# A change to a kernel

A Trainium2 kernel in raw Bass. Each change is traced through the code before it is run; then its result is given, and at the end why.

## The inputs

From the reference program:

~~~python
kernel_name = 'mk_xattn_ffn_d2_seqx_r8_7f0c51'
~~~

The reference program's inputs, by name, type and shape:

~~~text
x: float32 [32, 128, 128]
ctx_1024: float32 [32, 77, 128]
mask_1x1xSxS2_ik0: int32 [1, 1, 128, 77]
L0_xattn_wq: float32 [1024, 128]
L0_xattn_wk: float32 [256, 128]
L0_xattn_wv: float32 [256, 128]
L0_xattn_wo: float32 [128, 1024]
L0_xattn_q_norm_w: float32 [64]
L0_xattn_k_norm_w: float32 [64]
L0_ffn_wg: float32 [8, 128]
L0_ffn_w1: float32 [8, 256, 128]
L0_ffn_w3: float32 [8, 256, 128]
L0_ffn_w2: float32 [8, 128, 256]
L1_xattn_w_q: float32 [128, 128]
L1_xattn_w_k: float32 [128, 128]
L1_xattn_w_v: float32 [128, 128]
L1_xattn_w_o: float32 [128, 128]
L1_ffn_wqkv: float32 [2, 128, 1536]
L1_ffn_q_scale: float32 [2, 64]
L1_ffn_k_scale: float32 [2, 64]
L1_ffn_wo: float32 [2, 512, 128]
L1_ffn_ln_g: float32 [2, 128]
L1_ffn_ln_b: float32 [2, 128]
L1_ffn_w1: float32 [2, 128, 682]
L1_ffn_b1: float32 [2, 682]
L1_ffn_w2: float32 [2, 341, 128]
L1_ffn_b2: float32 [2, 128]
~~~

## The kernel

This version passes the check below. Parts that the changes do not touch are left out, as marked.

~~~python
from contextlib import ExitStack
import numpy as np
import concourse.bass as bass
from concourse import mybir
F32 = mybir.dt.float32
F32R = mybir.dt.float32r
BF16 = mybir.dt.bfloat16
I32 = mybir.dt.int32
U32 = mybir.dt.uint32
ALU = mybir.AluOpType
ACT = mybir.ActivationFunctionType
AX = mybir.AxisListType
NB = 32
T = 128
D = 128
SK = 77
H0, HK0, DH0 = 16, 4, 64
NE, INTER = 8, 256
# ... lines 19 to 24 left out
GB = 4
# ... lines 26 to 31 left out
SEG = 2
NBS = NB // SEG
TB = NBS * T // 128
ROOM = NBS * T + 128
NT = TB * 2 + NE
YROWS = NT * 128
ZROWS = (NE * ROOM + 128 + 2047) // 2048 * 2048
class It:
    def __init__(self, i, phase, n, unroll, part):
        self.i, self.phase, self.n, self.unroll, self.part = i, phase, n, unroll, part
        self.static = type(i) is int
    def b(self, lag):
        if self.static and not 0 <= self.i - lag < self.n:
            return None
        return self.i - lag
    def m(self, lag, size):
        return (self.phase - lag) % size
    def seen(self, lag):
        return not self.static or self.i >= lag
    def upto(self, lag, base=0):
        last = min(self.i - lag, self.n - 1) if self.static else self.i - lag
        return last + base + 1
def pipeline(eng, n, lags, unroll, body, parts=None, between=None):
    assert lags % unroll == 0 and (n - lags) % unroll == 0
    ends = (parts or []) + [n]
    for i in range(lags):
        body(It(i, i % unroll, n, unroll, 0))
    for part, end in enumerate(ends):
        first = lags if part == 0 else ends[part - 1]
        assert (end - first) % unroll == 0
        if part > 0 and between is not None:
            between(part - 1)
        with eng.Fori(first, end - unroll + 1, unroll) as r:
            for u in range(unroll):
                body(It(r + u, u, n, unroll, part))
    for i in range(n, n + lags):
        body(It(i, i % unroll, n, unroll, len(ends) - 1))
    if between is not None:
        between(len(ends) - 1)
def past(b):
    return type(b) is not int or b >= 0
# ... lines 73 to 76 left out
def program(nc, out, x_in, ctx_in, mask_in, wq0_in, wkv0_in, wo0_in, nrm0_in, wg_in, w1e_in, w3e_in, w2e_in,
            l1_in, wqkv_in, qks_in, wol_in, lng_in, w1l_in, b1l_in, w2l_in,
            ident_in, band_in, rot_in, keyi_in, head_in):
    with ExitStack() as ctx:
# ... lines 81 to 84 left out
        def at(name, shape, dt=F32):
            size = 2 if dt == BF16 else 4
            for n in shape[1:]:
                size *= n
            t = nc.alloc_sbuf_tensor_at(name, shape, dt, offset=room[0])
            room[0] += (size + 31) // 32 * 32
            assert room[0] <= nc.sbuf_usable_end, name
            return t
        R = [ctx.enter_context(nc.psum_tensor(f"slot{i}", [128, 2, 512], F32)) for i in range(4)]
        def bank(k):
            return R[k // 2][:, k % 2, :]
        X = at("X", [128, NB, D])
# ... lines 97 to 100 left out
        ident = at("ident", [128, 128])
# ... lines 102 to 109 left out
        keyi = at("keyi", [128, GB, NE])
# ... lines 111 to 114 left out
        expert = at("expert", [128, NE])
        region = at("region", [128, NE])
        steps = at("steps", [128, NBS])
# ... lines 118 to 124 stand in the diff
        r_["id"] = at("r_id", [128, NB, 2])
        r_["oh"] = at("r_oh", [128, 4, 2, NE])
        r_["M"] = at("r_M", [128, 4, NE], BF16)
        r_["Ms"] = at("r_Ms", [128, SEG, NE], BF16)
        r_["red"] = at("r_red", [128, NE])
# ... lines 130 to 136 stand in the diff
        r_["dn"] = at("r_dn", [128, NB])
        h_ = {}
        h_["gt"] = at("h_gt", [128, NE, NBS])
# ... lines 140 to 142 left out
        h_["ge"] = at("h_ge", [128, NT, NE])
        h_["et"] = at("h_et", [128, NT])
        h_["gn"] = at("h_gn", [128, NT, NE])
        h_["st"] = at("h_st", [128, NT])
        h_["of"] = at("h_of", [128, NT])
        h_["ba"] = at("h_ba", [128, NT])
        table = {}
        h_["dx"] = at("h_dx", [128, SEG, NE])
        h_["eq"] = at("h_eq", [128, 2 * NBS, NE])
        h_["sh"] = at("h_sh", [128, 2 * NBS])
        for n in ("expert", "read"):
            table[n] = at("t_" + n, [128, SEG * NT], I32)
# ... lines 155 to 163 left out
        stage = at("stage", [128, 2, 2048])
# ... lines 165 to 219 left out
        c_ = {}
# ... lines 221 to 257 left out
        f["xn"] = at("f_xn", [128, GB, 128])
# ... lines 259 to 263 left out
        xs = [nc.dram_tensor(f"routed{h}", (ZROWS, D), F32, kind="Internal").ap() for h in range(SEG)]
        ys = nc.dram_tensor("answers", (SEG * YROWS, D), F32, kind="Internal").ap()
        made = {}
        def S(name):
            if name not in made:
                made[name] = sem(name)
            return made[name]
        def load(e):
            def laid(dst, src, done):
                names = "abcd"[:len(dst.shape) - 1]
                e.dma_start(dst[:].rearrange(f"p {' '.join(names)} -> p ({' '.join(names)})"), src).then_inc(S(done), 16)
            half = NB // 2 * D
            e.dma_start(stage[:, 0, 0:1024], wq0_in).then_inc(S("stage0_in"), 16)
            e.dma_start(stage[:, 1, 0:512], wkv0_in).then_inc(S("stage1_in"), 16)
            e.dma_start(X[:, 0:NB // 2, :], x_in[:, 0:half].rearrange("p (b d) -> p b d", d=D)).then_inc(S("x0_in"), 16)
            for dst, src in ((ident, ident_in), (band, band_in), (mask, mask_in), (nrm0, nrm0_in), (wg, wg_in)):
                laid(dst, src, "const_in")
            laid(ctx_sb, ctx_in, "ctx_in")
            e.dma_start(X[:, NB // 2:NB, :], x_in[:, half:2 * half].rearrange("p (b d) -> p b d", d=D)).then_inc(S("x1_in"), 16)
            for dst, src in ((wo0, wo0_in), (head, head_in), (keyi, keyi_in), (l1, l1_in), (wol, wol_in), (w2l, w2l_in),
                             (lng, lng_in), (b1l, b1l_in), (rot, rot_in), (qks, qks_in), (w2e, w2e_in)):
# ... lines 285 to 295 stand in the diff
        def split_act(e):
            for n, (dst, w) in enumerate(((wq0[0][:], 1024), (wkv0[0][:], 512))):
                e.wait_ge(S(f"stage{n}_in"), 16)
                e.activation(dst, stage[:, n, 0:w], ACT.Copy).then_inc(S("high"), 1)
            e.wait_ge(S("const_in"), 16 * N_CONST)
            e.activation(identb[:], ident[:], ACT.Copy).then_inc(S("high"), 1)
# ... lines 302 to 305 left out
        def staged_experts(n):
            return stage[:, n, :].rearrange("p (a b) -> p a b", b=INTER)
        def split_expert_act(e, n):
            e.wait_ge(S(f"stage{n}_in"), 32)
            e.activation(half_of_experts(w13[0], n), staged_experts(n), ACT.Copy).then_inc(S("high"), 1)
        def split_expert_dve(e, n):
            e.wait_ge(S("high"), 7 + n + 1)
            e.tensor_tensor(half_of_experts(w13[1], n), staged_experts(n), half_of_experts(w13[0], n).bitcast(F32),
                            ALU.subtract).then_inc(S("split"), 1)
        def split_dve(e):
# ... lines 316 to 322 left out
            for n, ((hi, lo), w) in enumerate(((wq0, 1024), (wkv0, 512))):
                e.wait_ge(S("high"), n + 1)
                e.tensor_tensor(lo[:], stage[:, n, 0:w], hi[:].bitcast(F32), ALU.subtract).then_inc(S("split"), 1)
# ... lines 326 to 334 left out
        def first_stats(e, n):
            b = n * ST
            e.wait_ge(S(f"x{2 * b // NB}_in"), 16)
            for u in range(ST):
                e.bn_stats(st[:, u, :], X[:, b + u, :]).then_inc(S("stat0"), 1)
# ... lines 340 to 367 left out
        A_PART = 24
        def a_tensor(e):
            e.wait_ge(S("split"), 2)
            e.wait_ge(S("const"), 4)
            e.wait_ge(S("counted"), 9)
            def logits(b):
                e.wait_ge(S("r_v"), count(b, 2, 4))
                e.matmul(R[1][:, 1, 128:128 + NE], r_["xT"][:], wg[:], start=True, stop=True).then_inc(S("r_p"), 1)
            def body(it):
                b = it.b(2)
                if b is not None:
# ... lines 379 to 384 left out
                    for c in range(8):
                        mm = e.transpose(R[1][:, c // 4, 128 * (c % 4):128 * (c % 4) + 128],
                                         a["q"][:, 128 * c:128 * c + 128], ident[:])
                    mm.then_inc(S("a_qT"), 1)
                b = it.b(1)
                if b is not None:
# ... lines 391 to 393 left out
                    if it.static:
# ... lines 395 to 406 left out
                if b is not None:
                    for half, slot in ((0, 2), (1, 3)):
# ... lines 409 to 415 left out
                        for c in range(8):
                            h = 8 * half + 4 * (c // 4) + 2 * (c % 2) + c // 2 % 2
                            mm = e.transpose(R[slot][0:SK, c // 4, 128 * (c % 4):128 * (c % 4) + 128], a["p"][:, h, :], ident[:])
# ... lines 419 to 426 left out
                b5 = it.b(5)
                if b5 is not None:
                    if it.seen(2):
                        e.wait_ge(S("a_qTe"), it.upto(2))
# ... lines 431 to 437 stand in the diff
                    e.wait_ge(S("a_kTe"), count(b))
                    for half, slot in ((0, 2), (1, 3)):
# ... lines 440 to 445 left out
                        if half == 1 and b5 is not None:
                            logits(b5)
# ... lines 448 to 452 left out
                if b5 is not None:
                    if b is None:
                        logits(b5)
                    if it.m(5, 4) == 3:
                        e.wait_ge(S("r_M"), count(b5))
                        e.wait_ge(S("r_Ms"), count(b5))
                        e.wait_ge(S("r_v"), count(b5, 4, 4))
                        e.matmul(R[1][:, 1, 160:192], upper[:], r_["M"][:].rearrange("p a b -> p (a b)"), start=True, stop=False)
                        for j in range(GB):
                            for k in range(j):
                                e.matmul(R[1][:, 1, 160 + NE * j:168 + NE * j], onesb[:], r_["M"][:, k, :], start=False, stop=False)
                            mm = e.matmul(R[1][:, 1, 160 + NE * j:168 + NE * j], onesb[:], r_["Ms"][:, it.part, :],
                                          start=False, stop=(j == GB - 1))
                        mm.then_inc(S("r_pf"), 4)
                b = it.b(3)
                if b is not None:
                    if b5 is not None:
                        e.wait_ge(S("r_v"), count(b5, 4, 4))
                        if it.m(5, 4) == 3:
                            e.wait_ge(S("r_ps"), count(b5))
                    if it.seen(1):
                        e.wait_ge(S("ac_v"), it.upto(1))
                    if it.static:
# ... lines 476 to 492 left out
                if b is not None:
                    e.wait_ge(S("ac_xn"), count(b))
                    e.transpose(R[0][:, 1, 384:512], a["xn"][:, it.m(0, 2), :], ident[:]).then_inc(S("ac_xTp"), 1)
                b = it.b(1)
                if b is not None:
                    e.wait_ge(S("a_k"), count(b, 3, 3))
                    for c in range(4):
                        mm = e.transpose(R[0][:, 1, SK * c:SK * c + SK],
                                         a["kn"][0:SK, c, :, :].rearrange("p a b -> p (a b)"), ident[0:SK, 0:SK])
                    mm.then_inc(S("a_pj"), 1)
                b = it.b(4)
                if b is not None:
                    if it.seen(1):
                        e.wait_ge(S("a_ev"), nth(it.upto(1), 3, 3))
                    if it.static:
# ... lines 508 to 513 left out
                if it.static and it.i == 3:
                    e.wait_ge(S("late_in"), 16 * N_LATE)
            def totals(h):
                e.wait_ge(S("ac_oTe"), (A_PART - 3 if h == 0 else NB))
# ... lines 518 to 524 stand in the diff
                if b is not None:
                    e.wait_ge(S("a_qT"), count(b))
                    e.activation(a["qT"][:].rearrange("p (a c) t -> p a (c t)", a=2), R[1][:], ACT.Copy).then_inc(S("a_qTe"), 1)
                b = it.b(1)
                if b is not None:
                    e.wait_ge(S("a_pj"), count(b, 1, 3))
                    if past(b - 1):
# ... lines 532 to 539 left out
                if b is not None:
                    e.wait_ge(S("a_pj"), count(b, 2, 3))
                    if past(b - 1):
# ... lines 543 to 545 left out
                    if past(b - 1):
# ... lines 547 to 561 left out
                if it.static and 2 <= it.i <= 3:
                    split_expert_act(e, it.i - 2)
            pipeline(e, NB, 8, 4, body, [A_PART])
# ... lines 565 to 575 left out
        def layernorm(e, src, dst, b, m):
            return e.tensor_scalar(dst[:, m:m + 1, :], rows(src, b), mv[:, bass.ds(b, 1), 0:1].rearrange("p a b -> p (a b)"),
                                   rs[:, bass.ds(b, 1)], ALU.subtract, ALU.mult)
        def a_vector(e):
            e.wait_ge(S("rs"), 1)
            def largest(b, it, half, slot):
                s = R[slot][:, :, 0:4 * SK].rearrange("p a (j k) -> p a j k", k=SK)
                h = slice(8 * half, 8 * half + 8)
                e.wait_ge(S(("ac_Sa", "ac_Sb")[half]), count(b))
                e.tensor_reduce(a["mx"][:, h], s, AX.X, ALU.max, negate=True).then_inc(S(("ac_mxa", "ac_mxb")[half]), 1)
                e.wait_ge(S("a_rq"), count(b))
                e.wait_ge(S(("ac_mxa", "ac_mxb")[half]), count(b))
                e.tensor_tensor(a["nm"][:, h], a["mx"][:, h], a["rq"][:, it.m(2, 2), h], ALU.mult)\
                    .then_inc(S(("a_nma", "a_nmb")[half]), 1)
            def step(b, n):
                return (b - 3) * 8 + 4 * n
            def chosen(b):
                e.wait_ge(S("r_v"), count(b, 4, 4))
                e.tensor_copy(r_["id"][:, bass.ds(b - 3, GB), :], r_["ix"][:, :, 0:2]).then_inc(S("r_g"), 4)
                e.tensor_tensor(r_["dl"][:, bass.ds(b - 3, GB)], r_["mx"][:, :, 1], r_["mx"][:, :, 0], ALU.subtract)\
                    .then_inc(S("r_dl"), 4)
                e.wait_ge(S("r_g"), step(b, 1))
                e.tensor_tensor(r_["oh"][:].rearrange("p a b k -> p (a b) k"),
                                r_["id"][:, bass.ds(b - 3, GB), :].rearrange("p a b -> p (a b)").unsqueeze(2).to_broadcast([128, 2 * GB, NE]),
# ... lines 600 to 606 stand in the diff
                e.tensor_reduce(r_["red"][:], r_["M"][:].rearrange("p a b -> p b a"), AX.X, ALU.add).then_inc(S("r_g"), 4)
                e.wait_ge(S("r_ps"), count(b))
                for k in range(2):
                    i = e.tensor_tensor(r_["t"][:, :, k, :], r_["oh"][:, :, k, :], r_["pf"][:], ALU.mult)
                i.then_inc(S("r_g"), 4)
                e.wait_ge(S("r_g"), step(b, 3))
                e.tensor_tensor(r_["Ms"][:, h, :], r_["Ms"][:, h, :], r_["red"][:], ALU.add).then_inc(S("r_Ms"), 4)
# ... lines 614 to 620 stand in the diff
                e.wait_ge(S("r_n"), h + 1)
                e.tensor_tensor(w["gt"][:], R[1][:, 1, 192:192 + NE].unsqueeze(2).to_broadcast([128, NE, NBS]),
                                steps[:].unsqueeze(1).to_broadcast([128, NE, NBS]), ALU.is_gt).then_inc(S("r_nr"), 1)
                e.wait_ge(S("r_nr"), h + 1)
                e.tensor_reduce(w["nt"][:], w["gt"][:], AX.X, ALU.add).then_inc(S("h_"), 1)
# ... lines 626 to 628 left out
                e.tensor_reduce(w["cu"][:], w["cm"][:], AX.X, ALU.add).then_inc(S("h_"), 1)
                e.wait_ge(S("h_"), 9 * h + 3)
                e.tensor_tensor(w["ge"][:], tile[:].unsqueeze(2).to_broadcast([128, NT, NE]),
                                w["cu"][:].unsqueeze(1).to_broadcast([128, NT, NE]), ALU.is_ge).then_inc(S("h_"), 1)
                e.wait_ge(S("h_"), 9 * h + 4)
                e.tensor_reduce(w["et"][:], w["ge"][:], AX.X, ALU.add).then_inc(S("h_"), 1)
                e.tensor_tensor(w["gn"][:], w["ge"][:], w["nt"][:].unsqueeze(1).to_broadcast([128, NT, NE]), ALU.mult).then_inc(S("h_"), 1)
                e.wait_ge(S("h_"), 9 * h + 6)
                e.tensor_reduce(w["st"][:], w["gn"][:], AX.X, ALU.add).then_inc(S("h_"), 1)
                e.tensor_scalar(table["expert"][:, n], w["et"][:], float(NE - 1), None, ALU.min).then_inc(S("r_tab"), 1)
# ... lines 639 to 646 left out
                e.tensor_scalar(table["read"][:, n], w["ba"][:], float(NE * ROOM), None, ALU.min).then_inc(S("r_tab"), 1)
# ... lines 648 to 651 left out
            def answers(h):
                w = h_
                b = slice(NBS * h, NBS * h + NBS)
                flat2 = lambda t: t[:, b, :].rearrange("p a b -> p (a b)")
                e.wait_ge(S("h_dx"), 2 * h + 2)
                e.tensor_tensor(w["eq"][:], flat2(r_["id"]).unsqueeze(2).to_broadcast([128, 2 * NBS, NE]),
                                expert[:].unsqueeze(1).to_broadcast([128, 2 * NBS, NE]), ALU.is_equal).then_inc(S("r_w"), 1)
                e.wait_ge(S("r_w"), 4 * h + 1)
                e.tensor_tensor(w["eq"][:], w["eq"][:], w["dx"][:, h, :].unsqueeze(1).to_broadcast([128, 2 * NBS, NE]), ALU.mult)\
                    .then_inc(S("r_w"), 1)
                e.wait_ge(S("r_w"), 4 * h + 2)
                e.tensor_reduce(w["sh"][:], w["eq"][:], AX.X, ALU.add).then_inc(S("r_w"), 1)
                e.wait_ge(S("r_w"), 4 * h + 3)
                e.scalar_tensor_tensor(out=flat2(r_["pos"]), in0=w["sh"][:], scalar=float(h * YROWS), in1=flat2(r_["pr"]),
                                       op0=ALU.add, op1=ALU.add).then_inc(S("r_w"), 1)
            def sums(b, half):
                h = slice(8 * half, 8 * half + 8)
                e.wait_ge(S(("ac_expa", "ac_expb")[half]), count(b))
                e.tensor_reduce(a["sum"][:, h], a["p"][:, h, :], AX.X, ALU.add).then_inc(S("a_sum"), 1)
                e.wait_ge(S("a_sum"), count(b, 1 + 2 * half, 4))
                e.reciprocal(a["rc"][:, h], a["sum"][:, h]).then_inc(S("a_sum"), 1)
            def body(it):
                b = it.b(0)
                if b is not None:
                    layernorm(e, X, a["xn"], b, it.m(0, 2)).then_inc(S("ac_xn"), 1)
                b5 = it.b(5)
# ... lines 678 to 687 stand in the diff
                    e.tensor_copy(a["pT"][0:SK, 8:16, :].rearrange("p (a c) t -> p a (c t)", a=2), R[3][0:SK, :, :])\
                        .then_inc(S("ac_pTb"), 1)
                if b5 is not None:
                    e.wait_ge(S("r_p"), count(b5, 1, 2))
                    e.tensor_copy(r_["xT"][:], R[1][:, 1, 0:128]).then_inc(S("r_v"), 1)
                b = it.b(2)
                if b is not None:
                    largest(b, it, 0, 2)
                if b5 is not None:
                    e.wait_ge(S("r_p"), count(b5, 2, 2))
                    apart(e)
                    e.max(r_["mx"][:, m, :], R[1][:, 1, 128:128 + NE]).then_inc(S("r_v"), 1)
                    e.wait_ge(S("r_v"), count(b5, 3, 4))
                    apart(e)
# ... lines 702 to 708 stand in the diff
                    e.tensor_reduce(a["ssk"][0:SK, :], a["sqk"][0:SK, :].rearrange("p (h d) -> p h d", d=DH0),
                                    AX.X, ALU.add).then_inc(S("a_var"), 1)
# ... lines 711 to 714 left out
                    e.tensor_reduce(a["ssq"][:], a["sq"][:].rearrange("p (h d) -> p h d", d=DH0), AX.X, ALU.add)\
                        .then_inc(S("a_var"), 1)
                b = it.b(2)
                if b is not None:
                    largest(b, it, 1, 3)
                b = it.b(1)
                if b is not None:
                    e.wait_ge(S("a_var"), count(b, 3, 4))
                    if past(b - 1):
# ... lines 724 to 747 left out
                if b4 is not None:
                    e.wait_ge(S("ac_wo"), count(b4))
                    e.tensor_tensor(rows(X, b4), rows(X, b4), R[0][:, 0:1, 0:128], ALU.add).then_inc(S("ac_add"), 1)
# ... lines 751 to 755 left out
                if b4 is not None:
                    e.wait_ge(S("ac_add"), count(b4))
                    apart(e)
                    e.bn_stats(st[:, 0, :], rows(X, b4)).then_inc(S("ac_bn"), 1)
                    stats_tail(e, b4, S("ac_bn"), S("ac_ag"), S("ac_ve"))
                if it.static and it.i < NB // ST:
                    if it.i >= 2:
                        split_expert_dve(e, it.i - 2)
                    if it.i < NB // ST - 1:
# ... lines 765 to 771 stand in the diff
            e.tensor_scalar(r_["w"][:, 0, :], r_["dn"][:], 1.0, None, ALU.add).then_inc(S("r_w"), 1)
            e.wait_ge(S("r_w"), 9)
# ... lines 774 to 782 left out
        def root(e, b):
            apart(e)
            return e.tensor_tensor(rs[:, bass.ds(b, 1)], mv[:, bass.ds(b, 1), 1:2].rearrange("p a b -> p (a b)"),
                                   nhalf[:, 0:1], ALU.pow)
        def scatter(e, it, j, lag):
            b = it.b(lag)
            if b is not None:
# ... lines 790 to 803 stand in the diff
                    split_context(e, a, it, b)
                b = it.b(1)
                if b is not None:
                    e.wait_ge(S("a_ev"), count(b, 2, 3))
                    if past(b - 1):
# ... lines 809 to 813 left out
                    if past(b - 1):
# ... lines 815 to 824 left out
                if b is not None:
                    e.wait_ge(S("a_var"), count(b, 4, 4))
                    if past(b - 2):
# ... lines 828 to 833 left out
                if it.static and it.i < NB // ST - 1:
                    first_roots(e, it.i + 1)
# ... lines 836 to 842 stand in the diff
                e.wait_ge(S("a_pj"), count(it.i - 4, 2, 3))
            e.tensor_copy(t["c"][0][:, m:m + 1, :], rows(ctx_sb, b)).then_inc(S("ac_ch"), 1)
# ... lines 845 to 848 left out
        LAST = SEG * NT - 1
        def b_tensor(e):
            e.wait_ge(S("ac_add"), count(NB - 1))
            e.wait_ge(S("ac_xl"), count(NB - 1))
            e.wait_ge(S("a_kTe"), count(NB - 1))
# ... lines 854 to 859 stand in the diff
                    m = it.m(0, 4)
                    if past(b - 2):
                        e.wait_ge(S("b_xl"), count(b - 2))
                    e.wait_ge(S(f"b_x{m}"), 4 * (b - m) + 16)
                    e.transpose(bank(m % 2)[:, 0:128], t["x"][:, m, :], ident[:]).then_inc(S("b_T1"), 1)
# ... lines 865 to 871 stand in the diff
                    passes(e, bank(2 + q), [x[:, q, :] for x in t["xT"]],
                           [w[:, bass.ds(k, 1), :].rearrange("p a b -> p (a b)") for w in w13]).then_inc(S("b_H"), 1)
                b = it.b(2)
                if b is not None:
                    q = it.m(2, 2)
                    if past(b - 2):
                        e.wait_ge(S("b_gT"), count(b - 2))
                    e.wait_ge(S("b_g"), count(b))
                    for c in range(2):
                        mm = e.transpose(bank(4 + q)[:, 128 * c:128 * c + 128], t["g"][:, q, 128 * c:128 * c + 128], ident[:])
                    mm.then_inc(S("b_T2"), 1)
# ... lines 883 to 889 stand in the diff
                    for c in range(2):
# ... lines 891 to 897 stand in the diff
                b = it.b(0)
                if b is not None:
                    q = it.m(0, 2)
                    e.wait_ge(S("b_T1"), count(b))
                    if past(b - 2):
# ... lines 903 to 910 left out
                if b is not None:
                    q = it.m(2, 2)
                    if past(b - 2):
# ... lines 914 to 916 left out
            pipeline(e, SEG * NT, 4, 4, body)
        def b_vector(e):
            t = g_
            def body(it):
# ... lines 921 to 927 left out
                if b is not None:
                    q = it.m(1, 2)
                    if past(b - 2):
# ... lines 931 to 934 left out
                if b is not None:
                    m = it.m(3, 4)
                    e.wait_ge(S("b_Y"), count(b))
                    if past(b - 4):
                        e.wait_ge(S(f"b_out{m}"), 4 * (b - m))
                    e.tensor_copy(t["y"][:, m, :], bank(6 + m % 2)[:, 0:128]).then_inc(S("b_ye"), 1)
            pipeline(e, SEG * NT, 4, 4, body)
        def b_sync(e):
            t = g_
            def body(it):
                b = it.b(0)
                if b is not None:
                    m = it.m(0, 4)
                    k = e.value_load(table["read"][0:1, bass.ds(b, 1)], min_val=0, max_val=NE * ROOM)
                    if past(b - 4):
                        e.wait_ge(S("b_T1"), count(b - 4))
                    e.dma_start(t["x"][:, m, :], xs[it.part][bass.ds(k, 128), :]).then_inc(S(f"b_x{m}"), 16)
                b = it.b(8)
                if b is not None:
                    m = it.m(8, 4)
                    e.wait_ge(S("b_ye"), count(b))
                    e.dma_start(ys[bass.ds(b * 128, 128), :], t["y"][:, m, :]).then_inc(S(f"b_out{m}"), 16)
# ... lines 957 to 964 stand in the diff
            routed(0)
            pipeline(e, SEG * NT, 8, 4, body, [NT], between)
        d_weights = ((0, slice(0, 1536), wqkv[0], 48), (1, slice(0, 1536), wqkv[1], 48),
                     (0, slice(0, 2 * HID), w1l[0], 64), (0, slice(2 * HID, 4 * HID), w1l[1], 64))
        def split_layers_act(e, n):
            half, cols, (hi, _), value = d_weights[n]
            e.wait_ge(S(f"stage{half}_in"), value)
            e.activation(hi[:], stage[:, half, cols], ACT.Copy).then_inc(S("high"), 1)
        def split_layers_dve(e, n):
            half, cols, (hi, lo), _ = d_weights[n]
            e.wait_ge(S("high"), 9 + n + 1)
            e.tensor_tensor(lo[:], stage[:, half, cols], hi[:].bitcast(F32), ALU.subtract).then_inc(S("split"), 1)
        def c_tensor(e):
            t = c_
# ... lines 979 to 981 left out
            def body(it):
                for half, slot in ((0, 2), (1, 3)):
                    b = it.b(5)
                    if b is not None:
# ... lines 986 to 992 left out
                        for k in range(8):
                            mm = e.transpose(R[1][0:SK, k // 4, 128 * (k % 4):128 * (k % 4) + 128],
                                             t["p"][:, it.m(5, 2), 8 * half + k, :], ident[:])
# ... lines 996 to 1048 left out
                if b is not None:
                    e.wait_ge(S("ac_xn"), count(b, base=NB))
                    e.transpose(R[0][:, 1, 128:256], t["xn"][:, it.m(2, 2), :], ident[:]).then_inc(S("ac_xTp"), 1)
# ... lines 1052 to 1057 left out
        def c_scalar(e):
            t = c_
# ... lines 1060 to 1062 left out
            def body(it):
# ... lines 1064 to 1086 left out
                if it.static and 0 <= it.i <= 3:
                    split_layers_act(e, it.i)
            pipeline(e, NB, 8, 4, body)
        def c_vector(e):
            t = c_
# ... lines 1092 to 1094 left out
            def largest(b, half, slot):
                s = R[slot][:, :, 0:4 * SK].rearrange("p a (j k) -> p a j k", k=SK)
                e.wait_ge(S(("ac_Sa", "ac_Sb")[half]), count(b, base=NB))
                e.tensor_reduce(t["nm"][:, 8 * half:8 * half + 8], s, AX.X, ALU.max, negate=True)\
                    .then_inc(S(("ac_mxa", "ac_mxb")[half]), 1)
            def body(it):
                b = it.b(2)
# ... lines 1102 to 1111 stand in the diff
                        e.scalar_tensor_tensor(out=rows(X, b), in0=t["yg"][:, m, k:k + 1, :], scalar=r_["w"][:, k, bass.ds(b, 1)],
                                               in1=rows(X, b), op0=ALU.mult, op1=ALU.add).then_inc(S("c_mix"), 1)
                    e.wait_ge(S("c_mix"), count(b, 2, 2))
                    apart(e)
                    e.bn_stats(st[:, 1, :], rows(X, b)).then_inc(S("c_st"), 1)
                    e.wait_ge(S("c_st"), count(b, 1, 3))
                    apart(e)
# ... lines 1119 to 1128 stand in the diff
                    e.scalar_tensor_tensor(out=t["qT"][1][:, it.m(3, 2), :], in0=R[0][:, 0, 0:128], scalar=float(DH1) ** -0.5,
                                           in1=t["qT"][0][:, it.m(3, 2), :].bitcast(F32), op0=ALU.mult, op1=ALU.subtract)\
# ... lines 1131 to 1154 left out
                if b4 is not None:
                    e.tensor_tensor(rows(X, b4), rows(X, b4), R[0][:, 1:2, 256:384], ALU.add).then_inc(S("ac_add"), 1)
                if b4 is not None:
                    e.wait_ge(S("ac_add"), count(b4, base=NB))
                    apart(e)
                    e.bn_stats(st[:, 0, :], rows(X, b4)).then_inc(S("ac_bn"), 1)
                    stats_tail(e, b4, S("ac_bn"), S("ac_ag"), S("ac_ve"), base=NB)
                if it.static and 0 <= it.i <= 3:
                    split_layers_dve(e, it.i)
                if it.static and it.i in (1, 2):
# ... lines 1165 to 1167 left out
            pipeline(e, NB, 8, 4, body)
        def c_pool(e):
            e.wait_ge(S("r_w"), 8)
            for m in range(4):
                e.wait_ge(S(f"b_out{m}"), 16 * SEG * NT // 4)
            def body(it):
                b = it.b(0)
                if b is not None:
                    m = it.m(0, 4)
                    if past(b - 4):
                        e.wait_ge(S("c_mix"), count(b - 4, 2, 2))
                    apart(e)
                    e.tensor_copy(c_["gi"][:, m, :], r_["pos"][:, bass.ds(b, 1), :].rearrange("p a b -> p (a b)")).then_inc(S("c_gi"), 1)
                    e.wait_ge(S("c_gi"), count(b))
# ... lines 1182 to 1188 stand in the diff
                    root(e, b).then_inc(S("c_rs"), 1)
                b = it.b(2)
                if b is not None:
                    m = it.m(2, 4)
                    if past(it.i - 6):
                        e.wait_ge(S("c_proj"), count(it.i - 6))
                    apart(e)
                    e.tensor_copy(c_["c"][:, m:m + 1, :], rows(ctx_sb, b)).then_inc(S("ac_ch"), 1)
# ... lines 1197 to 1200 left out
            pipeline(e, NB, 8, 4, body)
        def load_d(e):
            e.wait_ge(S("b_Y"), LAST + 1)
            e.dma_start(stage[:, 0, 0:1536], wqkv_in[:, 0:1536]).then_inc(S("stage0_in"), 16)
            e.dma_start(stage[:, 1, 0:1536], wqkv_in[:, 1536:3072]).then_inc(S("stage1_in"), 16)
            e.wait_ge(S("split"), 5)
            e.dma_start(stage[:, 0, 0:4 * HID], w1l_in).then_inc(S("stage0_in"), 16)
# ... lines 1208 to 1219 left out
        def da_tensor(e, l):
            t, B = d, NB * l
            da_start(e, l)
            e.wait_ge(S("split"), 8)
            e.wait_ge(S("d_con"), 7)
            def body(it):
                b = it.b(2)
                if b is not None:
                    x = [x[:, it.m(2, 2), :] for x in t["hT"]]
                    if past(b - 1):
                        e.wait_ge(S("d_rot"), count(b - 1, 3, 3, base=B))
                    if past(b - 1):
# ... lines 1232 to 1287 left out
                if b is not None:
                    e.wait_ge(S(f"d_z_{it.m(1, 4)}"), 8 * (b + B) + 32 - 8 * it.m(1, 4))
                    e.transpose(R[1][:, 0, 128:256], t["z"][:, it.m(1, 4), :], ident[:]).then_inc(S("d_zT"), 1)
# ... lines 1291 to 1344 left out
        def da_vector(e, l):
            t, B = d, NB * l
            da_start(e, l)
            def body(it):
# ... lines 1349 to 1355 left out
                    e.tensor_tensor(t["on"][:, it.m(5, 2), :].rearrange("p (a j k) -> p a j k", a=2, j=4), o[:, :, :, 0:64],
                                    rc.unsqueeze(3).to_broadcast([128, 2, 4, 64]), ALU.mult).then_inc(S("d_div"), 1)
                b = it.b(0)
                if b is not None and l == 0:
                    e.tensor_scalar(rows(Z, b), rows(X, b), mv[:, bass.ds(b, 1), 0:1].rearrange("p a b -> p (a b)"),
                                    rs[:, bass.ds(b, 1)], ALU.subtract, ALU.mult).then_inc(S("d_zn"), 1)
# ... lines 1362 to 1403 left out
                b5 = it.b(5)
                if b5 is not None:
                    e.wait_ge(S("d_wo"), count(b5, base=B))
                    e.tensor_tensor(rows(Z, b5), rows(Z, b5), R[1][:, 0:1, 0:128], ALU.add).then_inc(S("d_add"), 1)
# ... lines 1408 to 1432 left out
        def da_sync(e, l):
# ... lines 1434 to 1438 left out
            def body(it):
                b = it.b(0)
                if b is not None:
# ... lines 1442 to 1448 left out
                    e.dma_start(d["z"][:, m:m + 1, 0:64], Z[:, bass.ds(b, 1), 0:64]).then_inc(S(f"d_z_{m}"), 16)
                    e.dma_start(d["z"][1:128, m:m + 1, 64:128], Z[0:127, bass.ds(b, 1), 64:128]).then_inc(S(f"d_z_{m}"), 16)
                b = it.b(5)
                if b is not None:
                    s = S(f"d_h2_{it.m(5, 4)}")
                    e.wait_ge(S("d_add"), count(b, base=B))
                    e.dma_start(H2[:, bass.ds(b, 1), 0:64], Z[:, bass.ds(b, 1), 0:64]).then_inc(s, 16)
                    e.dma_start(H2[1:128, bass.ds(b, 1), 64:128], Z[0:127, bass.ds(b, 1), 64:128]).then_inc(s, 16)
# ... lines 1457 to 1533 left out
                            i = e.tensor_scalar(t["xn"][:, j:j + 1, :], rows(H2, bj),
                                                mv[:, bass.ds(bj, 1), 0:1].rearrange("p a b -> p (a b)"), rs[:, bass.ds(bj, 1)],
                                                ALU.subtract, ALU.mult)
# ... lines 1537 to 1562 left out
        def df_sync(e):
            def body(it):
                b = it.b(2)
                if b is not None:
                    m = it.m(2, 2)
                    e.wait_ge(S("f_o"), count(b))
                    e.dma_start(out[:, bass.ds(b * 512, 512)], f["o"][:, m, :]).then_inc(S(f"out{m}"), 16)
# ... lines 1570 to 1664 left out
def kernel(**inputs):
# ... lines 1666 to 1670 left out
    for name, value in laid.items():
        value = np.ascontiguousarray(value)
        arrays["in_" + name] = value
        args[name + "_in"] = nc.dram_tensor("in_" + name, value.shape, mybir.dt.from_np(value.dtype), kind="ExternalInput").ap()
# ... lines 1675 to 1678 left out
~~~

## The check

Each version is built for the chip and then run in the instruction-level simulator with its race detector on. The run must end, and the outputs must be finite and agree with the reference within bounds. A version can fail by a data race, a semaphore race, a deadlock, NaN or inf, wrong values, a read of memory that it has not written, or a refusal by the build. The simulator fills memory that was never written with NaN and refuses most reads of bytes that still belong to an earlier tile. The race detector takes semaphore waits and drains, with what follows from them, as order. Queue order serves between TensorE's matmuls and transposes, except in the row-tile case below; on another engine it does not order a compute instruction's write after an earlier compute instruction's read, whatever the distance. It also counts as data races, when nothing orders them, two engines on one PSUM bank and 32-partition quadrant, reads included; two matmuls from different row tiles of one tiling mode into one bank and quadrant; and two Pool instructions in which different Q7 cores both read or both write the same 16 partitions, the cores being counted from each operand's start partition. A wait on an engine's compute instruction covers its earlier compute instructions. Most reads of SBUF or PSUM bytes last written under another tensor's name are refused, padding included.

## Change 1, to the kernel above

~~~diff
--- before.py
+++ after.py
@@ -118,7 +118,7 @@
         order = at("order", [128, NE, NE])
         tile = at("tile", [128, NT])
         r_ = {}
-        r_["xn"] = at("r_xn", [128, 4, 128])
+        r_["xn"] = at("r_xn", [128, 2 * GB, 128])
         r_["xT"] = at("r_xT", [128, 128])
         r_["mx"] = at("r_mx", [128, 4, 8])
         r_["ix"] = at("r_ix", [128, 4, 8], U32)
@@ -130,7 +130,7 @@
         r_["pf"] = at("r_pf", [128, 4, NE])
         r_["t"] = at("r_t", [128, 4, 2, NE])
         r_["pr"] = at("r_pr", [128, NB, 2])
-        r_["ps"] = at("r_ps", [128, 4, 2], U32)
+        r_["ps"] = at("r_ps", [128, 2, GB, 2], U32)
         r_["pos"] = at("r_pos", [128, NB, 2], U32)
         r_["dl"] = at("r_dl", [128, NB])
         r_["w"] = at("r_w", [128, 2, NB])
@@ -285,11 +285,10 @@
                 laid(dst, src, "late_in")
             e.wait_ge(S("zeros"), 1)
             nothing = zero[:].unsqueeze(1).to_broadcast([128, ZROWS // 512, 512])
+            for n, src in enumerate((w1e_in, w3e_in)):
+                e.wait_ge(S("split"), n + 1)
+                e.dma_start(stage[:, n, :], src).then_inc(S(f"stage{n}_in"), 16)
             for h in range(SEG):
-                if h == 1:
-                    for n, src in enumerate((w1e_in, w3e_in)):
-                        e.wait_ge(S("split"), n + 1)
-                        e.dma_start(stage[:, n, :], src).then_inc(S(f"stage{n}_in"), 16)
                 e.dma_start(xs[h].rearrange("(p r) d -> p (r d)", p=128).rearrange("p (r d) -> p r d", d=512), nothing)\
                     .then_inc(S(f"cleared{h}"), 16)
         N_CONST, N_LATE = 5, 11
@@ -431,7 +430,7 @@
                     if it.static and it.seen(4):
                         e.wait_ge(S("ac_oTe"), it.upto(4))
                     e.wait_ge(S("r_v"), count(b5, 1, 4))
-                    e.transpose(R[1][:, 1, 0:128], r_["xn"][:, it.m(5, 4), :], ident[:]).then_inc(S("r_p"), 1)
+                    e.transpose(R[1][:, 1, 0:128], r_["xn"][:, it.m(5, 8), :], ident[:]).then_inc(S("r_p"), 1)
                 b = it.b(2)
                 if b is not None:
                     e.wait_ge(S("a_qTe"), count(b))
@@ -518,7 +517,7 @@
                 e.wait_ge(S("r_Ms"), 4 + NBS * (h + 1))
                 e.matmul(R[1][:, 1, 192:192 + NE], onesb[:], r_["Ms"][:, h, :], start=True, stop=True).then_inc(S("r_n"), 1)
                 e.wait_ge(S("r_nr"), h + 1)
-            pipeline(e, NB, 8, 4, body, [A_PART], totals)
+            pipeline(e, NB, 8, 8, body, [A_PART], totals)
         def a_scalar(e):
             def body(it):
                 b = it.b(2)
@@ -600,7 +599,7 @@
                                 expert[:].unsqueeze(1).to_broadcast([128, 2 * GB, NE]), ALU.is_equal).then_inc(S("r_g"), 4)
                 e.wait_ge(S("r_g"), step(b, 2))
                 e.tensor_tensor(r_["M"][:], r_["oh"][:, :, 0, :], r_["oh"][:, :, 1, :], ALU.add).then_inc(S("r_M"), 4)
-            def places(b, h):
+            def places(b, h, p):
                 e.wait_ge(S("r_pf"), count(b))
                 e.tensor_tensor(r_["pf"][:], R[1][:, 1, 160:192].rearrange("p (a b) -> p a b", b=NE),
                                 region[:].unsqueeze(1).to_broadcast([128, GB, NE]), ALU.add).then_inc(S("r_ps"), 4)
@@ -614,7 +613,7 @@
                 e.wait_ge(S("r_g"), step(b, 4))
                 e.tensor_reduce(r_["pr"][:, bass.ds(b - 3, GB), :], r_["t"][:], AX.X, ALU.add).then_inc(S("r_g"), 16)
                 e.wait_ge(S("r_g"), step(b, 8))
-                e.tensor_copy(r_["ps"][:], r_["pr"][:, bass.ds(b - 3, GB), :]).then_inc(S("r_at"), 4)
+                e.tensor_copy(r_["ps"][:, p, :, :], r_["pr"][:, bass.ds(b - 3, GB), :]).then_inc(S("r_at"), 4)
             def tables(h):
                 w = h_
                 n = slice(NT * h, NT * h + NT)
@@ -678,10 +677,10 @@
                 if b5 is not None:
                     m = it.m(5, 4)
                     e.wait_ge(S("ac_rs"), count(b5))
-                    if past(b5 - 4):
-                        e.wait_ge(S(f"r_sc{m}"), 8 * (b5 - m))
+                    if past(b5 - 8):
+                        e.wait_ge(S(f"r_sc{it.m(5, 8)}"), 4 * (b5 - it.m(5, 8)))
                     apart(e)
-                    layernorm(e, X, r_["xn"], b5, m).then_inc(S("r_v"), 1)
+                    layernorm(e, X, r_["xn"], b5, it.m(5, 8)).then_inc(S("r_v"), 1)
                 b = it.b(3)
                 if b is not None:
                     e.wait_ge(S("ac_PTb"), count(b))
@@ -702,7 +701,7 @@
                     e.max_index(r_["ix"][:, m, :], r_["mx"][:, m, :], R[1][:, 1, 128:128 + NE]).then_inc(S("r_v"), 1)
                     if m == 3:
                         chosen(b5)
-                        places(b5, it.part)
+                        places(b5, it.part, it.m(8, 8) // GB)
                 b = it.b(1)
                 if b is not None:
                     e.wait_ge(S("a_k"), count(b, 1, 3))
@@ -765,7 +764,7 @@
                         first_stats(e, it.i + 1)
                     else:
                         e.wait_ge(S("rs"), NB // ST)
-            pipeline(e, NB, 8, 4, body, [A_PART], tables)
+            pipeline(e, NB, 16, 8, body, [A_PART], tables)
             for h in range(SEG):
                 answers(h)
             e.wait_ge(S("r_ex"), 1)
@@ -790,14 +789,16 @@
                 e.wait_ge(S("r_at"), b + (GB - j))
                 apart(e)
                 for k in range(2):
-                    e.indirect_dma_start(xs[it.part][:, :], bass.IndirectOffsetOnAxis(ap=r_["ps"][:, j, k:k + 1], axis=0),
-                                         r_["xn"][:, j, :], None).then_inc(S(f"r_sc{j}"), 16)
+                    e.indirect_dma_start(xs[it.part][:, :], bass.IndirectOffsetOnAxis(ap=r_["ps"][:, it.m(lag, 8) // GB, j, k:k + 1], axis=0),
+                                         r_["xn"][:, it.m(lag, 8), :], None).then_inc(S(f"r_sc{it.m(lag, 8)}"), 16)
         def a_pool(e):
             e.wait_ge(S("ctx_in"), 16)
             def body(it):
-                if it.phase > 0:
-                    scatter(e, it, it.phase - 1, 9)
-                if it.phase == 3:
+                if it.static and it.i == 7:
+                    e.wait_ge(S("cleared0"), 16)
+                if it.phase % 4 > 0:
+                    scatter(e, it, it.phase % 4 - 1, 9)
+                if it.phase % 4 == 3:
                     scatter(e, it, 3, 8)
                 b = it.b(0)
                 if b is not None:
@@ -836,7 +837,7 @@
             def cleared(h):
                 if h == 0:
                     e.wait_ge(S("cleared1"), 16)
-            pipeline(e, NB, 8, 4, body, [A_PART], cleared)
+            pipeline(e, NB, 8, 8, body, [A_PART], cleared)
         def split_context(e, t, it, b):
             m = it.m(0, 4)
             if past(it.i - 4):
@@ -854,6 +855,7 @@
             e.wait_ge(S("ac_expb"), count(NB - 1))
             e.wait_ge(S("split"), 4)
             t = g_
+            expert_of = [e.alloc_register(f"expert_of{j}") for j in range(8)]
             def body(it):
                 b = it.b(0)
                 if b is not None:
@@ -865,7 +867,9 @@
                 b = it.b(1)
                 if b is not None:
                     q = it.m(1, 2)
-                    k = e.value_load(table["expert"][0:1, bass.ds(b, 1)], min_val=0, max_val=NE - 1)
+                    if it.m(1, 4) == 0:
+                        e.load(expert_of[it.m(1, 8):it.m(1, 8) + 4], table["expert"][0:1, bass.ds(b, 4)])
+                    k = e.snap(expert_of[it.m(1, 8)], min_val=0, max_val=NE - 1)
                     if past(b - 2):
                         e.wait_ge(S("b_g"), count(b - 2))
                     e.wait_ge(S("b_xl"), count(b))
@@ -883,7 +887,7 @@
                 b = it.b(3)
                 if b is not None:
                     q = it.m(3, 2)
-                    k = e.value_load(table["expert"][0:1, bass.ds(b, 1)], min_val=0, max_val=NE - 1)
+                    k = e.snap(expert_of[it.m(3, 8)], min_val=0, max_val=NE - 1)
                     if past(b - 2):
                         e.wait_ge(S("b_ye"), count(b - 2))
                     e.wait_ge(S("b_gT"), count(b))
@@ -891,7 +895,7 @@
                         mm = e.matmul(bank(6 + q)[:, 0:128], t["gT"][:, q, c, :], w2e[:, bass.ds(2 * k + c, 1), :].rearrange("p a b -> p (a b)"),
                                       start=(c == 0), stop=(c == 1))
                     mm.then_inc(S("b_Y"), 1)
-            pipeline(e, SEG * NT, 4, 4, body)
+            pipeline(e, SEG * NT, 8, 8, body)
         def b_scalar(e):
             t = g_
             def body(it):
@@ -957,8 +961,8 @@
             def routed(h):
                 if h < SEG:
                     e.wait_ge(S("r_tab"), 3 * h + 3)
-                    for j in range(GB):
-                        e.wait_ge(S(f"r_sc{j}"), 32 * (NBS // GB) * (h + 1))
+                    for j in range(2 * GB):
+                        e.wait_ge(S(f"r_sc{j}"), 16 * (NBS // GB) * (h + 1))
             def between(part):
                 if part + 1 < SEG:
                     routed(part + 1)
@@ -1102,10 +1106,14 @@
                 if b is not None:
                     e.wait_ge(S("c_rs"), count(b))
                     layernorm(e, X, t["xn"], b, it.m(2, 2)).then_inc(S("ac_xn"), 1)
+                b = it.b(4)
+                if b is not None:
+                    largest(b, 0, 2)
+                    largest(b, 1, 3)
                 b = it.b(1)
                 if b is not None:
                     m = it.m(1, 4)
-                    e.wait_ge(S(f"c_g{m}"), 8 * (b - m) + 32)
+                    e.wait_ge(S(f"r_sc{m}"), 8 * (b - m) + 32 + 4 * NB)
                     for k in range(2):
                         if k == 1:
                             e.wait_ge(S("c_mix"), count(b, 1, 2))
@@ -1119,10 +1127,6 @@
                     e.bn_aggr(agg[:, 1, :], st[:, 1, :]).then_inc(S("c_st"), 1)
                     e.wait_ge(S("c_st"), count(b, 2, 3))
                     e.tensor_tensor(rows(mv, b), agg[:, 1:2, :], eps[:, 1:2, :], ALU.add).then_inc(S("c_st"), 1)
-                b = it.b(4)
-                if b is not None:
-                    largest(b, 0, 2)
-                    largest(b, 1, 3)
                 b = it.b(3)
                 if b is not None:
                     e.wait_ge(S("ac_v"), count(b, base=NB))
@@ -1182,7 +1186,7 @@
                     apart(e)
                     for k in range(2):
                         e.indirect_dma_start(c_["yg"][:, m, k, :], None, ys[:, :],
-                                             bass.IndirectOffsetOnAxis(ap=c_["gi"][:, m, k:k + 1], axis=0)).then_inc(S(f"c_g{m}"), 16)
+                                             bass.IndirectOffsetOnAxis(ap=c_["gi"][:, m, k:k + 1], axis=0)).then_inc(S(f"r_sc{m}"), 16)
                 b = it.b(1)
                 if b is not None:
                     e.wait_ge(S("c_st"), count(b, 3, 3))
~~~

### Trace

1. Hunks in order.
- `r_["xn"]` grows from 4 to 8 slots; `r_["ps"]` becomes `[128, 2, GB, 2]`.
- `load`: the expert weight DMAs (`stage{n}_in`, waits on `split`) move ahead of both clearing DMAs (`cleared{h}`).
- `a_tensor`: the transpose reads slot `it.m(5, 8)`; unroll 8.
- `places` gets `p` and writes `r_["ps"][:, p]`.
- `a_vector`: reuse wait on `r_sc0..7`, slot `it.m(5, 8)`, `p = it.m(8, 8) // GB`; pipeline `(NB, 16, 8)`.
- `scatter`, `a_pool`: 8 slots, 8 semaphores, new `cleared0` wait at i = 7, unroll 8.
- `b_tensor`: 8 registers, `e.load` of four entries, `e.snap`; pipeline `(SEG * NT, 8, 8)`.
- `routed`: waits on 8 semaphores.
- `c_vector`: `largest` moves ahead of the mix; the gather wait moves to `r_sc{m}`.
- `c_pool`: gathers increment `r_sc{m}`.

2. Constants: NBS = 16, TB = 16, NT = 40, SEG * NT = 80. Asserts of `pipeline`: (32, 8, 8, [24]) gives 8 % 8, 24 % 8, parts 8..24 and 24..32, all divisible. (32, 16, 8, [24]): 16 % 8, 16 % 8, parts 16..24 and 24..32. (80, 8, 8): 72 % 8 = 0. All hold. Each `Fori` starts at a multiple of 8, so phase equals i % 8 throughout.

3. `a_vector` with lags 16. Iterations 0..15 are static, all with part 0, as iterations 8..15 were before. `tables(0)` still runs between i = 23 and 24. The tail runs i = 32..47; for i ≥ 40 every printed `it.b(lag)` has lag ≤ 5 and returns None. `tables(1)` follows. The reason for 16: `past(b5 - 8)` is always true for a register value, and with lags 8 the first trip would have b5 = 3. With 16 the first trip has b5 = 11, so the wait is valid. The static blocks need `it.i < NB // ST`; ST is left out, but `split_expert_dve(e, it.i - 2)` indexes two stage halves, so the bound is 4 and unaffected.

4. `r_["xn"]` reuse. Each scatter of b adds 32 to `r_sc{b % 8}`. The layernorm of b5 = 8 waits `r_sc0 >= 4 * 8 = 32` (scatter of b = 0); b5 = 13 waits `r_sc5 >= 32`; b5 = 31 waits `r_sc7 >= 4 * 24 = 96` (b = 7, 15, 23). Can a later scatter fill the count? The scatter of b5 waits `r_at`, raised after that layernorm, so no. The read by the transpose of b5 − 8 is covered by the Vector wait on `r_p` for a later b5.

5. Scatter indices. Phase 1: j = 0, lag 9, i = 9, b = 0, `it.m(9, 8)` = 0, half 0. Phase 3: i = 11, b = 2 (lag 9) and b = 3 (lag 8, slot 3). Phase 5: i = 13, b = 4, slot 4, half 1. Phase 7: i = 15, b = 6 and b = 7, half 1. Last: i = 39, b = 30 and 31, slots 6 and 7. `places` runs at b5 = 3, i = 8, p = 0; b5 = 7, i = 12, p = 4 // 4 = 1; b5 = 11, i = 16, p = 0. Writer and reader halves agree. `xs[it.part]`: i ≤ 23 scatters b ≤ 15, i = 25 scatters b = 16 after `cleared1`.

6. Overwrite of `r_["ps"]`: does `places` for group 8..11 wait for the scatters of 0..3? The layernorms of b5 = 8..11 precede it on Vector and wait `r_sc0..3 >= 32`, the full completions of those scatters. The half is free before the copy. Group 12..15 is covered likewise through `r_sc4..7`.

7. `cleared0`. The wait at static i = 7 precedes the first scatter at i = 9. Any cycle? The clears now queue behind waits on `split` 1 and 2, which `split_dve` raises after `high` 1 and 2 from the first stage loads; neither depends on the clears or scatters. The expert weights arrive earlier, and each still waits for the split that reads its half.

8. `routed`. Per part each slot gets two scatters, 64: `16 * 4 * (h + 1)` = 64, 128. For h = 0, can the scatter of b = 16 disturb the wait on `r_sc0 >= 64`? It is issued only after its layernorm waited `r_sc0 >= 64`, so 64 is reached only by b = 0 and 8, the same ordering as the old 128 count.

9. `b_tensor` registers. Load at i = 1: b = 0, `it.m(1, 8)` = 0, registers 0..3 get entries 0..3. At i = 5: registers 4..7 get entries 4..7. At i = 9: registers 0..3 get entries 8..11. Lag-3 use: entry 3 at i = 6, before i = 9; entry 7 at i = 10, before the reload at i = 13; entry 6 at i = 9 reads register 6, untouched. Last load: b = 76, entries 76..79, in range; entry 79 is used at i = 82. Each value is snapped at its use, so no stale cached value is carried. Table ordering: the load at b = 40 (i = 41) follows the `b_x0` wait for b = 40 at i = 40, whose DMA follows `routed(1)` with `r_tab >= 6`; entries 40..43 are all in part 1, and 36..39 in part 0. The load at b = 0 follows `b_x0 >= 16`, after `r_tab >= 3`. The load's four registers never wrap, as `it.m(1, 8)` is 0 or 4. The Trainium skill does not say whether the builder takes a four-register `e.load`.

10. Reused `r_sc0..3` in phase C. After phase A each holds 4 × 32 = 128 = `4 * NB`. Gather of b adds 32: b = 0 waits 160, b = 4 waits 192, b = 31 waits 224 + 32 + 128 = 384, and 128 + 8 × 32 = 384. Are all scatters finished before the first gather increments? `c_pool` waits `b_out{m}` in full; the last of those stores follow `routed(1)` on Sync, which waited 128 on all eight. Gather b + 4 waits `c_mix` of b, which follows the Vector wait. The Trainium skill, "DMA: Bandwidth & Descriptors", asks for one semaphore per in-flight slot, and both DMAs on a slot are waited as a full 32. No different increments can meet one wait.

11. The moved `largest(b, 0, 2)`, `largest(b, 1, 3)`. They wait `ac_Sa`, `ac_Sb` for b = i − 4, and now precede the mix of i − 1. A cycle needs the scores of i − 4 to depend on that mix. The mix feeds `c_st`, `root` at lag 1, the layernorm at lag 2, the transpose, `qT` at lag 3 and scores at lag 4; the scores of i − 4 depend on `qT` written at Vector iteration i − 1, and the `ac_xn` of i − 2 is issued just before. The order of c_tensor's body is mostly left out. The write of `t["nm"]` against the exp of b − 1: `largest` has no wait of its own, and relies on the scores overwriting R[2], R[3] after that exp. The waits jumped over, `c_g`, `c_mix`, `c_st`, come from Pool gathers waiting `c_mix` of b − 4 and from Vector itself; they are too old to have carried that order. The new predecessor `layernorm` writes `t["xn"]`, unrelated.

12. Space: `r_["xn"]` adds 2048 bytes, `r_["ps"]` 32. The total cannot be formed. Semaphores: `r_sc4..7` are added and `c_g0..3` are dropped, net zero.

13. Weighing. No printed line shows a fault. The riskiest new access is the gather wait on the shared `r_sc{m}`, closed by `c_pool`'s wait on `b_out{m}` behind `routed(1)`; next is the `r_["ps"]` overwrite, closed by `4 * (b5 - it.m(5, 8))`. Open risks lie in the build (registers, SBUF room) and in unseen orderings. The forecast is a pass.

Verdict before the run: it passes the check (chance of passing: 66 in 100).

### Result

The version passed the check. It also gave the right result on a Trainium2 chip.

## Why change 1 passed

A near version failed with a data race:

~~~text
RaceCondition: Single-core race (core 0)
WRITE(r_ps_85) without proper synchronization with prior op READ(r_ps_85) that updates r_sc0 to 16, but this WRITE only waited on r_sc0 >= 0.
Prior Instruction I-8359 :  PL DMACopy out=[dt.float32@routed0_set:[[128, 18432], [1, 128]]] in=[dt.float32@r_xn_73_set:[[1024, 128], [1, 128]], dt.uint32@r_ps_85_set:[[8, 128], [1, 1]], R[Pool_last_index_8357]] queue=qPoolDynamic mode=Copy oob_is_err=True cce_op=AluOpType.bypass single_packet=False ant_dge_precooked=False  update:S[r_sc0]+=16
Current Instruction I-3920 : DVE TensorCopy out=[dt.uint32@r_ps_85_set:[[8, 128], [1, 8]]] in=[dt.float32@r_pr_84_set+8:[[64, 128], [1, 8]]]  update:S[r_at]+=4
~~~

From that version to this one (the hunks that bear on the fault; 3 others are left out):

~~~diff
--- before.py
+++ after.py
@@ -131,5 +131,5 @@
         r_["t"] = at("r_t", [128, 4, 2, NE])
         r_["pr"] = at("r_pr", [128, NB, 2])
-        r_["ps"] = at("r_ps", [128, 4, 2], U32)
+        r_["ps"] = at("r_ps", [128, 2, GB, 2], U32)
         r_["pos"] = at("r_pos", [128, NB, 2], U32)
         r_["dl"] = at("r_dl", [128, NB])
@@ -600,5 +600,5 @@
                 e.wait_ge(S("r_g"), step(b, 2))
                 e.tensor_tensor(r_["M"][:], r_["oh"][:, :, 0, :], r_["oh"][:, :, 1, :], ALU.add).then_inc(S("r_M"), 4)
-            def places(b, h):
+            def places(b, h, p):
                 e.wait_ge(S("r_pf"), count(b))
                 e.tensor_tensor(r_["pf"][:], R[1][:, 1, 160:192].rearrange("p (a b) -> p a b", b=NE),
@@ -614,5 +614,5 @@
                 e.tensor_reduce(r_["pr"][:, bass.ds(b - 3, GB), :], r_["t"][:], AX.X, ALU.add).then_inc(S("r_g"), 16)
                 e.wait_ge(S("r_g"), step(b, 8))
-                e.tensor_copy(r_["ps"][:], r_["pr"][:, bass.ds(b - 3, GB), :]).then_inc(S("r_at"), 4)
+                e.tensor_copy(r_["ps"][:, p, :, :], r_["pr"][:, bass.ds(b - 3, GB), :]).then_inc(S("r_at"), 4)
             def tables(h):
                 w = h_
@@ -679,5 +679,5 @@
                     e.wait_ge(S("ac_rs"), count(b5))
                     if past(b5 - 8):
-                        e.wait_ge(S(f"r_sc{m}"), 8 * (b5 - m) - 32)
+                        e.wait_ge(S(f"r_sc{it.m(5, 8)}"), 4 * (b5 - it.m(5, 8)))
                     apart(e)
                     layernorm(e, X, r_["xn"], b5, it.m(5, 8)).then_inc(S("r_v"), 1)
@@ -702,5 +702,5 @@
                     if m == 3:
                         chosen(b5)
-                        places(b5, it.part)
+                        places(b5, it.part, it.m(8, 8) // GB)
                 b = it.b(1)
                 if b is not None:
@@ -790,6 +790,6 @@
                 apart(e)
                 for k in range(2):
-                    e.indirect_dma_start(xs[it.part][:, :], bass.IndirectOffsetOnAxis(ap=r_["ps"][:, j, k:k + 1], axis=0),
-                                         r_["xn"][:, it.m(lag, 8), :], None).then_inc(S(f"r_sc{j}"), 16)
+                    e.indirect_dma_start(xs[it.part][:, :], bass.IndirectOffsetOnAxis(ap=r_["ps"][:, it.m(lag, 8) // GB, j, k:k + 1], axis=0),
+                                         r_["xn"][:, it.m(lag, 8), :], None).then_inc(S(f"r_sc{it.m(lag, 8)}"), 16)
         def a_pool(e):
             e.wait_ge(S("ctx_in"), 16)
~~~

The weak place is the index buffer `r_["ps"]`. Vector writes it in `places`, and the Pool scatters read it as DMA offsets. By the check's rules semaphore waits and drains, with what follows from them, are what can order such a write after that read.

In the earlier kernel, `r_sc{m} >= 8 * (b5 - m)` under `past(b5 - 4)` guarded `r_["xn"]` and also covered `r_["ps"]`: layernorms 4..7 waited for scatters 0..3 before `places` overwrote the indices.

With eight `xn` slots the guard is `past(b5 - 8)`, so layernorms 4..7 wait on no scatter. The near version kept one `r_["ps"]`. In its message, I-3920 reads `r_pr_84_set+8`, blocks 4..7, so it is `places` at b5 = 7. I-8359 brings `r_sc0` to 16, so it is the first scatter of block 0. The write had waited only on `r_sc0 >= 0`.

This version writes `r_["ps"][:, p, :, :]` with `p = it.m(8, 8) // GB`: blocks 0..3 use half 0, blocks 4..7 half 1. Half 0 is rewritten at b5 = 11, after layernorms 8..11 waited `4 * (b5 - it.m(5, 8))` = 32 on `r_sc0..3`, both DMAs of each scatter in full. The Trainium skill, "DMA: Bandwidth & Descriptors", states that only the full increment means a DMA has landed. Two halves with the near version's wait: not run.

The trace in hindsight. Step 6 decided it, with step 5 matching writer and reader halves: it asked whether `places` for blocks 8..11 waits for the scatters of 0..3 and closed it with the waits of 32. Step 13 ranked this access second, though it is where the near version failed. Step 3's reason for 16 lags does not hold: with lags 8 the first trip's wait at b5 = 3 would be `4 * (b5 - it.m(5, 8))` = 0, which asks for nothing, so the printed lines do not show that this wait needs 16. 

The result settles the doubts on the four-register `e.load`, SBUF room and the moved `largest` calls. Step 3 inferred the bound of 4 without `ST`. Step 11 rested on left-out lines of `c_tensor`, and its "too old to have carried that order" was a guess. Step 12 formed no space total.

To carry over. When a ring is deepened and its reuse wait moves further back, list every other buffer that the same DMAs read, index tables included, and check that each overwrite still follows a full completion wait on those DMAs.
